# A change to a kernel

A Trainium2 kernel in raw Bass. Each change is traced through the code before it is run; then its result is given, and at the end why.

## The inputs

The reference program's inputs, by name, type and shape:

~~~text
L0_attn_x: float32 [2, 1024, 128]
L0_attn_in_proj_w: float32 [512, 128]
L0_attn_conv_w: float32 [256, 1, 3]
L0_attn_conv_b: float32 [256]
L0_attn_x_proj_w: float32 [96, 256]
L0_attn_dt_proj_w: float32 [256, 64]
L0_attn_dt_proj_b: float32 [256]
L0_attn_D_param: float32 [256]
L0_attn_out_proj_w: float32 [128, 256]
L0_ffn_w_gate: float32 [352, 128]
L0_ffn_w_up: float32 [352, 128]
L0_ffn_w_down: float32 [128, 352]
L1_attn_W_kv_down: float32 [128, 128]
L1_attn_W_k_up: float32 [128, 128]
L1_attn_W_v_up: float32 [128, 128]
L1_attn_W_q: float32 [128, 128]
L1_attn_W_q_rope: float32 [128, 32]
L1_attn_W_k_rope: float32 [128, 32]
L1_attn_W_o: float32 [128, 128]
L1_ffn_w_up: float32 [512, 128]
L1_ffn_w_down: float32 [128, 512]
~~~

## The kernel

This version passes the check below. Parts that the changes do not touch are left out, as marked.

~~~python
import math
from contextlib import ExitStack
import concourse.bass as bass
from concourse import mybir
from concourse.alu_op_type import AluOpType as ALU
ACT = mybir.ActivationFunctionType
F32 = mybir.dt.float32
F16 = mybir.dt.float16
BF16 = mybir.dt.bfloat16
I32 = mybir.dt.int32
AX = mybir.AxisListType.X
P = 128
# ... lines 13 to 19 left out
ROPE, HD, NH, GH = 32, 8, 16, 4
SCORE_BANKS, MAX_BANKS, VALUE_BANK, SIDE_BANKS = (0, 1, 2), (3, 4), 5, (6, 7)
def attention_pieces(tiles):
    half = tiles // 2
    out = []
    for lo in (0, half):
        for kt in range(lo + half):
            first = max(kt, lo)
            out.append((kt, first * P, (lo + half - first) * P, lo // half))
    return out
def score_units(pieces):
    return [(p, list(range(h, h + BANK // w)))
            for p, (_, _, w, _) in enumerate(pieces) for h in range(0, GH, BANK // w)]
def maximum_units(tiles):
    out = []
    half = tiles // 2
    for part in (0, 1):
        for qt in range(half * part, tiles):
            first = half * P * part
            keys = min((qt + 1) * P - first, half * P)
            per = BANK // keys
            out += [(qt, list(range(h, h + per)), first, keys, part) for h in range(0, GH, per)]
    return out
def front_steps(b, tiles, cts):
    C = (0, 1)
    out = [("stats", "A", b, c) for c in C]
    for c in C:
        out += [("norm", "A", b, c), ("turn", "A", b, c)]
    if b == 0:
        out += [("mixer_weights",)]
    for ct in range(cts):
        out += [("xs", b, ct, c) for c in C]
    out += [("conv", b, ct) for ct in range(cts)]
    out += [("z", b, ct, c) for ct in range(cts) for c in C]
    out += [("logit", b, c) for c in C]
    if b == 0:
        out += [("fp4_quant", n) for n in range(3)]
    out += [("drive", b, ct) for ct in range(cts)]
    out += [("scan", b, ct) for ct in range(cts)]
    out += [("glu", b, ct) for ct in range(cts)]
    if b == 0:
        out += [("fp4_turn", n) for n in range(3)]
    out += [("skip", b, ct) for ct in range(cts)]
    out += [("mix", b, c) for c in C]
    out += [("stats", "B", b, c) for c in C]
    for c in C:
        out += [("norm", "B", b, c), ("qx", b, c, 0), ("qx", b, c, 1), ("turn", "B", b, c)]
    for j in range(tiles // 2 + 1):
        if j < tiles // 2:
            out += [("gu", b, 2 * j), ("gu", b, 2 * j + 1), ("qh", b, j, 0)]
        if j:
            out += [("hq", b, 2 * j - 2), ("hq", b, 2 * j - 1)]
        if j < tiles // 2:
            out += [("qh", b, j, 1)]
        if j:
            out += [("down", b, 2 * j - 2), ("down", b, 2 * j - 1)]
        if j < tiles // 2:
            out += [("qh", b, j, 2)]
    if b == 0:
        out += [("rope_weights",)]
    out += [("stats", "C", b, c) for c in C]
    for c in C:
        out += [("norm", "C", b, c), ("turn", "C", b, c)]
    for c in C:
        out += [("ckv", b, c), ("q", b, c), ("k", b, c), ("rope", b, c), ("rope_split", b, c), ("v", b, c)]
    return out
def ternary_steps(b, tiles):
    C = (0, 1)
    out = []
    if b == 0:
        out += [("ternary_alpha",)] + [("ternary_quant", k, part) for k in (0, 1) for part in (0, 1)]
    out += [("stats", "D", b, c) for c in C] + [("norm", "D", b, c) for c in C] + [("rms", b, c) for c in C]
    for c in C:
        out += [("rescale", b, c), ("turn", "D", b, c)]
    for n in range(tiles + 2):
        if n < tiles:
            out += [("up", b, n)]
        if 1 <= n <= tiles:
            out += [("hidden", b, n - 1)]
        if n >= 2:
            out += [("down2", b, n - 2)]
# ... lines 101 to 159 stand in the diff
        return [step + (0,), step + (1,)]
    if step[0] == "mixer_weights":
        return [step + (n,) for n in range(4)]
    if step[0] == "ternary_quant":
        return [step] if step[2] else []
    single = ("turn", "xs", "z", "logit", "mix", "hq", "down", "ckv", "q", "k", "rope", "v", "up", "hidden", "fp4_turn",
              "ternary_alpha", "attn_turn", "attn_out")
    return [step] if step[0] in single else []
def place_banks(steps, B):
    last = max(n for n, s in enumerate(steps) if s[0] == "weigh")
    first = min(n for n, s in enumerate(steps) if s[0] == "max")
    everything = tuple(range(8))
    bank, k = {}, 0
    for n, s in enumerate(steps):
        for u in filled_banks(s):
            ring = everything if n < first else SIDE_BANKS
            if n > last:
                ring = everything[:6]
            elif s[0] in ("up", "hidden") or (s[0] == "turn" and s[1] == "D"):
                ring = SIDE_BANKS[:1]
            bank[u] = ring[k % len(ring)]
            k += 1
    return bank
def two_layer_program(nc, x_in, in_proj_w, conv_w, conv_b, x_proj_w, dt_proj_w, dt_proj_b, D_param,
                      out_proj_w, w_gate, w_up4, w_down4, W_kv_down, W_k_up, W_v_up, W_q, W_q_rope,
                      W_k_rope, W_o, w_up, w_down, rotary, out):
    B, T, D = x_in.shape
    TB = T // P
    TH = TB // 2
    E = in_proj_w.shape[0] // 2
    CT = E // P
    R = dt_proj_w.shape[1]
    NI = w_gate.shape[0]
    F = w_up.shape[0]
    FT = F // P
    SCALE = 1.0 / math.sqrt(HD + ROPE)
    G = NH // GH
    KR = 3 * ROPE + 3 * HD
    VS = HD + 1
    PIECES = attention_pieces(TB)
    SCORES = score_units(PIECES)
    MAXIMA = maximum_units(TB)
    NP, NS, NM = len(PIECES), len(SCORES), len(MAXIMA)
    STEPS = schedule(B, TB, CT, G, PIECES, SCORES, NM)
    BANKS = place_banks(STEPS, B)
    KPARTS = [(k, min(P, NI - k)) for k in range(0, NI, P)]
    scores_until = lambda p: sum(u[0] <= p for u in SCORES)
    half_end = [max(p for p in range(NP) if PIECES[p][3] == h) for h in (0, 1)]
    assert T == 2 * BANK and D == P and len(KPARTS) == 3
# ... lines 209 to 215 stand in the diff
    def norm_seq(stage, b, c):
        return 2 * b + c if stage == "B" else 2 * B + 2 * b + c
    with ExitStack() as ctx:
        def sb(name, shape, dt=F32):
            return ctx.enter_context(nc.sbuf_tensor(name, shape, dt))
        def sem(name):
            return ctx.enter_context(nc.semaphore(name))
        bank = [ctx.enter_context(nc.psum_tensor(f"bank{i}", [P, BANK], F32)) for i in range(8)]
        x = sb("x", [P, B * TB, D])
        xn = [sb(f"xn{b}", [P, TB, D]) for b in range(B)]
        xT = [sb(f"xT{b}", [P, T]) for b in range(B)]
        ident = sb("ident", [P, P])
        identb = sb("identb", [P, P], BF16)
        mask_qk = sb("mask_qk", [P, P], BF16)
        mask_kq = sb("mask_kq", [P, P], BF16)
        zerob = sb("zerob", [P, P], BF16)
        zerof = sb("zerof", [P, P])
        meanmat = sb("meanmat", [P, P])
        onesmat = sb("onesmat", [P, P])
        half_neg = sb("half_neg", [P, TH])
        half_pos = sb("half_pos", [P, TH])
        probs = [sb(f"probs{i}", [P, GH, BANK]) for i in range(2)]
        raw = probs[0][:].rearrange("p h q -> p (h q)")
        in_raw = raw[:, 0:2 * E].rearrange("p (n d) -> p n d", d=D)
        out_raw = raw[:, 2 * E:3 * E]
        wgu_raw = raw[:, 3 * E:3 * E + 6 * D].rearrange("p (i n d) -> p i n d", i=2, d=D)
        wd_raw = raw[:, 3 * E + 6 * D:3 * E + 6 * D + NI]
        winT = sb("winT", [P, 2 * E])
        woutT = sb("woutT", [P, CT, D])
        cw = sb("cw", [P, CT, 3])
        cb = sb("cb", [P, CT])
        dpar = sb("dpar", [P, CT])
        dtb = sb("dtb", [P, CT])
        dtw = sb("dtw", [P, CT, R])
        xpw = sb("xpw", [R, E])
        meanw = sb("meanw", [R, 1])
        gbias = sb("gbias", [P, 1])
        ngbias = sb("ngbias", [P, 1])
        vrep = sb("vrep", [P, CT, P])
        xs = sb("xs", [P, CT, T + 2])
        xc = sb("xc", [P, CT, T])
        sz = sb("sz", [P, CT, T])
        gate = sb("gate", [P, T])
        ungate = sb("ungate", [P, T])
        drive = sb("drive", [P, CT, T])
# ... lines 261 to 268 left out
        binv = sb("binv", [P, QN // BLOCK])
        sgate = [sb(f"sgate{i}", [P, NI]) for i in range(2)]
        hprod = [sb(f"hprod{i}", [P, 2, NI]) for i in range(2)]
        hqT = [sb(f"hqT{i}", [P, 3, P]) for i in range(2)]
        wq = sb("wq", [P, D])
        wkd = sb("wkd", [P, D])
        wku = sb("wku", [P, D])
        wvu = sb("wvu", [P, D])
        wo = sb("wo", [P, D])
        wrope = sb("wrope", [P, 2, 2, ROPE])
        cossin = sb("cossin", [P, T])
        ckvT = sb("ckvT", [P, T])
        split = sb("split", [P, 4, T], F16)
        rsum = sb("rsum", [2 * ROPE, BANK])
        rot = sb("rot", [2 * ROPE, BANK])
        rsplit = [sb(f"rsplit{b}", [2 * ROPE, 2, T], F16) for b in range(B)]
        Qs = [sb(f"Qs{i}", [P, GH, T], F16) for i in range(2)]
        Ks = [sb(f"Ks{i}", [P, GH, T], F16) for i in range(2)]
        vaug = [sb(f"vaug{b}", [P, TB * NH * VS + 32]) for b in range(B)]
        mx = [sb(f"mx{i}", [P, GH, TB]) for i in range(2)]
        my = [sb(f"my{i}", [P, GH, TH]) for i in range(2)]
        negm = [sb(f"negm{i}", [GH * TB, P], F16) for i in range(2)]
        oT = [sb(f"oT{i}", [P, BANK]) for i in range(2)]
        rden = sb("rden", [P, TH, GH])
        wt_raw = [sb(f"wt_raw{k}", [P, F]) for k in range(2)]
        tern = sb("tern", [P, F])
        tneg = sb("tneg", [P, F])
        wupT = sb("wupT", [P, F])
        wdnT = sb("wdnT", [P, FT, D])
        hg = [xs[:, 0, i * F:(i + 1) * F] for i in range(2)]
        hT = [xs[:, 1, i * F:(i + 1) * F].rearrange("p (n k) -> p n k", k=P) for i in range(2)]
        junk = sb("junk", [P, F])
        asum = sb("asum", [P, 2])
        thr = sb("thr", [P, 4])
        ssq = sb("ssq", [P, TB])
        rms = sb("rms", [P, TB])
        rinv = sb("rinv", [P, TB])
        ss2 = sb("ss2", [P, TB])
        rms2 = sb("rms2", [P, TB])
        rinv2 = sb("rinv2", [P, TB])
        bst = [sb(f"bst{i}", [P, TH, 6]) for i in range(2)]
# ... lines 310 to 316 stand in the diff
        s_load = {n: sem("load_" + n) for n in n_load}
        (s_ident, s_ones, s_pad, s_stats, s_rstd, s_norm, s_xn, s_xnT, s_xT) = map(
            sem, ("ident", "ones", "pad", "stats", "rstd", "norm", "xn", "xnT", "xT"))
        (s_wprep, s_wcopied, s_vrep, s_xs, s_raw, s_xc, s_z, s_sz, s_logit, s_gates, s_drive, s_scan, s_glu, s_y, s_mix,
         s_x1) = map(sem, ("wprep", "wcopied", "vrep", "xs", "raw", "xc", "z", "sz", "logit", "gates", "drive", "scan",
                           "glu", "y", "mix", "x1"))
        (s_w4, s_w4T, s_w4c, s_gu, s_sg, s_hp, s_hq, s_hqT, s_hqc, s_dn, s_x2) = map(
            sem, ("w4", "w4T", "w4c", "gu", "sg", "hp", "hq", "hqT", "hqc", "dn", "x2"))
        (s_wrope, s_qps, s_qhi, s_qlo, s_kps, s_khi, s_klo, s_ckv, s_ckvT, s_rps, s_rturn, s_rope, s_vps, s_v, s_stored) = map(
            sem, ("wrope", "qps", "qhi", "qlo", "kps", "khi", "klo", "ckv", "ckvT", "rps", "rturn", "rope", "vps", "v", "stored"))
        s_slot = [sem(f"slot{i}") for i in range(2)]
        (s_mps, s_mx, s_m, s_mT, s_negm, s_mrow, s_sps, s_exp, s_pv, s_oT, s_ops, s_attn, s_aTps, s_aT, s_wops, s_x3) = map(
            sem, ("mps", "mx", "m", "mT", "negm", "mrow", "sps", "exp", "pv", "oT", "ops", "attn", "aTps", "aT", "wops", "x3"))
        (s_asum, s_alpha, s_thr, s_tern, s_tT, s_tc, s_ssq, s_rms, s_up, s_gelu, s_ss2, s_hTps, s_hT, s_dn2, s_rms2, s_x4,
         s_out) = map(sem, ("asum", "alpha", "thr", "tern", "ternT", "ternc", "ssq", "rms", "up", "gelu", "ss2", "hTps", "hT",
                            "dn2", "rms2", "x4", "out"))
        s_own = {e: sem("own_" + e) for e in ("dve", "act", "pool")}
        def linker(eng, name):
            n = [0]
            def link(ins):
                n[0] += 1
                ins.then_inc(s_own[name], 1)
                eng.wait_ge(s_own[name], n[0])
            return link
        def loaded(eng, name):
            eng.wait_ge(s_load[name], 16 * n_load[name])
        def run(parts):
            for name, *args in STEPS:
                if name in parts:
                    parts[name](*args)
        block = ctx.enter_context(nc.Block())
        @block.sync
        def _(sp):
            sp.dma_start(x[:, 0:TH, :], x_dram[:, 0:TH, :]).then_inc(s_load["x0"], 16)
            sp.dma_start(x[:, TH:TB, :], x_dram[:, TH:TB, :]).then_inc(s_load["x1"], 16)
            by_tile = lambda v: v.rearrange("(n p) -> p n", p=P)
            for dst, src in ((in_raw, in_proj_w.rearrange("(n p) d -> p n d", p=P)), (cw[:], conv_w.rearrange("(n p) a k -> p n (a k)", p=P)),
                             (cb[:], by_tile(conv_b)), (dpar[:], by_tile(D_param)), (dtb[:], by_tile(dt_proj_b)),
                             (dtw[:], dt_proj_w.rearrange("(n p) r -> p n r", p=P)), (xpw[:], x_proj_w[0:R, :]), (out_raw, out_proj_w)):
                sp.dma_start(dst, src, allow_slow_non_contiguous=True).then_inc(s_load["mixer"], 16)
            sp.wait_ge(s_pad, 1)
            for i, w in enumerate((w_gate, w_up4)):
                sp.dma_start(wgu_raw[:, i, 0:2, :], w[0:2 * P, :].rearrange("(n p) d -> p n d", p=P)).then_inc(s_load["fp4"], 16)
                sp.dma_start(wgu_raw[0:NI - 2 * P, i, 2, :], w[2 * P:NI, :]).then_inc(s_load["fp4"], 16)
            sp.dma_start(wd_raw, w_down4).then_inc(s_load["fp4"], 16)
            for dst, src in ((wq[:], W_q), (wkd[:], W_kv_down), (wku[:], W_k_up), (wvu[:], W_v_up), (wo[:], W_o), (cossin[:], rotary),
                             (wrope[:, 0, 0, :], W_q_rope), (wrope[:, 1, 0, :], W_k_rope)):
                sp.dma_start(dst, src).then_inc(s_load["att"], 16)
            sp.dma_start(x[:, TB:2 * TB, :], x_dram[:, TB:2 * TB, :]).then_inc(s_load["x2"], 16)
# ... lines 366 to 389 stand in the diff
            for i in range(B * G):
                if i == 0:
                    load_slot(1)
                sp.wait_ge(s_negm, i + 1)
                sp.dma_start(Qs[i % 2][KR:KR + 1, :, :], negm[i % 2][:]).then_inc(s_mrow, 16)
                if 1 <= i and i + 1 < B * G:
                    if (i + 1) % G == 0:
                        store_split((i + 1) // G)
                    load_slot(i + 1)
            for h in range(2 * B):
                sp.wait_ge(s_x4, h + 1)
                sp.dma_start(out_dram[:, h * TH:(h + 1) * TH, :], x[:, h * TH:(h + 1) * TH, :]).then_inc(s_out, 16)
            sp.wait_ge(s_out, 16 * 2 * B)
        @block.gpsimd
        def _(pool):
            link = linker(pool, "pool")
            nc.gpsimd.memset(zerof[:], 0.0)
            link(nc.gpsimd.memset(zerob[:], 0.0))
            nc.gpsimd.affine_select(out=ident[:], in_=zerof[:], compare_op=ALU.not_equal, fill=1.0, base=0,
                                    pattern=[[-1, P]], channel_multiplier=1).then_inc(s_ident, 1)
            nc.gpsimd.memset(half_neg[:], -0.5)
            nc.gpsimd.memset(half_pos[:], 0.5)
            nc.gpsimd.memset(meanmat[:], 1.0 / E)
            nc.gpsimd.memset(onesmat[:], 1.0)
            nc.gpsimd.memset(xs[:, :, 0:1], 0.0)
            link(nc.gpsimd.memset(xs[:, :, T + 1:T + 2], 0.0))
            link(nc.gpsimd.memset(wgu_raw[64:P, :, 2, :], 0.0))
            pool.sem_inc(s_pad, 1)
            def rest_of_constants():
                nc.gpsimd.affine_select(out=identb[:], in_=zerob[:], compare_op=ALU.not_equal, fill=1.0, base=0,
                                        pattern=[[-1, P]], channel_multiplier=1)
                nc.gpsimd.affine_select(out=mask_qk[:], in_=zerob[:], compare_op=ALU.is_ge, fill=MASKED, base=0,
                                        pattern=[[-1, P]], channel_multiplier=1)
                link(nc.gpsimd.affine_select(out=mask_kq[:], in_=zerob[:], compare_op=ALU.is_ge, fill=MASKED, base=0,
                                             pattern=[[1, P]], channel_multiplier=-1))
                for i in range(2):
                    link(nc.gpsimd.memset(Ks[i][96:P, :, :], 1.0))
                for b in range(B):
                    ins = nc.gpsimd.memset(vaug[b][:], 1.0)
                ins.then_inc(s_ones, 1)
            def stats(stage, b, c):
# ... lines 431 to 436 left out
            def turn(stage, b, c):
                if (stage, b, c) == ("A", 0, 1):
                    rest_of_constants()
            def rms_of(b, c):
                n = 2 * b + c
                v = rms[:, c * TH:(c + 1) * TH]
# ... lines 443 to 445 left out
            def finish(b, c):
# ... lines 447 to 450 left out
            def drive_of(b, ct):
# ... lines 452 to 455 left out
                nc.gpsimd.tensor_tensor(drive[:, ct, :], ungate[:], xc[:, ct, :], ALU.mult).then_inc(s_drive, 1)
            def glu(b, ct):
# ... lines 458 to 461 left out
                nc.gpsimd.tensor_tensor(drive[:, ct, :], drive[:, ct, :], sz[:, ct, :], ALU.mult).then_inc(s_glu, 1)
            run(dict(stats=stats, turn=turn, rms=rms_of, finish=finish, drive=drive_of, glu=glu))
        @block.scalar
        def _(act):
            def half(c):
                return slice(c * BANK, (c + 1) * BANK)
            def turn(stage, b, c):
                n = seq(stage, b, c)
                act.wait_ge(s_xnT, n + 1)
                nc.scalar.copy(xT[b][:, half(c)], bank[BANKS["turn", stage, b, c]][:]).then_inc(s_xT, 1)
# ... lines 472 to 481 left out
            def xs_of(b, ct, c):
                src = bank[BANKS["xs", b, ct, c]]
# ... lines 484 to 488 left out
                nc.scalar.copy(xs[:, ct, 1 + c * BANK:1 + (c + 1) * BANK], src[:]).then_inc(s_raw, 1)
            def z_of(b, ct, c):
                act.wait_ge(s_z, 4 * b + 2 * ct + c + 1)
                if b:
                    act.wait_ge(s_glu, CT * b)
                nc.scalar.activation(sz[:, ct, half(c)], bank[BANKS["z", b, ct, c]][:], ACT.Silu).then_inc(s_sz, 1)
            def logit(b, c):
                src = bank[BANKS["logit", b, c]]
                act.wait_ge(s_logit, 2 * b + c + 1)
                if b:
                    act.wait_ge(s_scan, CT * b)
                nc.scalar.activation(gate[:, half(c)], src[:], ACT.Sigmoid, bias=gbias[:])
                nc.scalar.activation(ungate[:, half(c)], src[:], ACT.Sigmoid, bias=ngbias[:], scale=-1.0).then_inc(s_gates, 1)
            def fp4_turn(n):
                src = bank[BANKS["fp4_turn", n]]
                act.wait_ge(s_w4T, n + 1)
                if n < 2:
                    nc.scalar.copy(wguT[:, n, :], src[:, 0:NI]).then_inc(s_w4c, 1)
                else:
                    nc.scalar.copy(wdT[:, 0:2, :], src[:, 0:2 * P].rearrange("p (n d) -> p n d", d=D))
                    nc.scalar.copy(wdT[0:NI - 2 * P, 2, :], src[0:NI - 2 * P, 2 * P:3 * P]).then_inc(s_w4c, 1)
            def gu(b, t):
                i = b * TB + t
                act.wait_ge(s_gu, i + 1)
                if i >= 2:
                    act.wait_ge(s_hp, i - 1)
                nc.scalar.activation(sgate[i % 2][:], bank[BANKS["gu", b, t, 0]][:, 0:NI], ACT.Silu).then_inc(s_sg, 1)
            def hq(b, t):
                i = b * TB + t
                src = bank[BANKS["hq", b, t]]
                act.wait_ge(s_hqT, i + 1)
                if i >= 2:
                    act.wait_ge(s_dn, i - 1)
                nc.scalar.copy(hqT[i % 2][:, 0:2, :], src[:, 0:2 * P].rearrange("p (n d) -> p n d", d=P))
                nc.scalar.copy(hqT[i % 2][0:NI - 2 * P, 2, :], src[0:NI - 2 * P, 2 * P:3 * P]).then_inc(s_hqc, 1)
            def ckv(b, c):
                act.wait_ge(s_ckv, 2 * b + c + 1)
                if b:
                    act.wait_ge(s_vps, 2 * b)
                nc.scalar.copy(ckvT[:, half(c)], bank[BANKS["ckv", b, c]][:]).then_inc(s_ckvT, 1)
            def high(name, ready, n, done):
# ... lines 530 to 536 stand in the diff
                act.wait_ge(s_vps, 2 * b + c + 1)
                act.wait_ge(s_ones, 1)
                dst = vaug[b][:, 0:TB * NH * VS].rearrange("p (k h c) -> p k h c", k=TB, c=VS)
                nc.scalar.copy(dst[:, c * TH:(c + 1) * TH, :, 0:HD],
                               bank[BANKS["v", b, c]][:].rearrange("p (k h d) -> p k h d", k=TH, d=HD)).then_inc(s_v, 1)
            def max_rows(i):
                act.wait_ge(s_mT, i + 1)
                if i >= 2:
                    act.wait_ge(s_mrow, 16 * (i - 1))
                nc.scalar.mul(negm[i % 2][:], bank[MAX_BANKS[0]][0:GH * TB, 0:P], -1.0).then_inc(s_negm, 1)
            def score(i, u):
                p, heads = SCORES[u]
                n = NP * i + p
                w = PIECES[p][2]
                act.wait_ge(s_sps, NS * i + u + 1)
                if n >= 2:
                    act.wait_ge(s_pv, n - 1)
                h0, nh = heads[0], len(heads)
                src = bank[SCORE_BANKS[(NS * i + u) % 3]][:, 0:nh * w].rearrange("p (h q) -> p h q", q=w)
                nc.scalar.activation(probs[n % 2][:, h0:h0 + nh, 0:w], src, ACT.Exp, scale=SCALE).then_inc(s_exp, 1)
            def take(i, h):
                act.wait_ge(s_pv, NP * i + half_end[h] + 1)
                if i >= 1:
                    act.wait_ge(s_ops, 2 * (i - 1) + h + 1)
                nc.scalar.copy(oT[h][:], bank[VALUE_BANK][:]).then_inc(s_oT, 1)
            def attn_turn(b, c):
                act.wait_ge(s_aTps, 2 * b + c + 1)
                nc.scalar.copy(xT[b][:, half(c)], bank[BANKS["attn_turn", b, c]][:]).then_inc(s_aT, 1)
            def ternary_alpha():
                act.wait_ge(s_alpha, 1)
                src = bank[BANKS["ternary_alpha",]]
                nc.scalar.mul(thr[:, 0:2], src[:, 0:2], 0.5 / (F * D))
                nc.scalar.mul(thr[:, 2:4], src[:, 0:2], -0.5 / (F * D)).then_inc(s_thr, 1)
            def ternary_quant(k, part):
                if part:
                    act.wait_ge(s_tT, k + 1)
                    src = bank[BANKS["ternary_quant", k, 1]]
                    nc.scalar.copy(wdnT[:].rearrange("p n d -> p (n d)") if k else wupT[:], src[:]).then_inc(s_tc, 1)
            def rms_of(b, c):
                act.wait_ge(s_norm, norm_seq("D", b, c) + 1)
                if b:
# ... lines 578 to 582 left out
            def up(b, t):
# ... lines 584 to 589 left out
                nc.scalar.activation(hg[i % 2], bank[BANKS["up", b, t]][:], ACT.Gelu).then_inc(s_gelu, 1)
# ... lines 591 to 594 left out
            run(dict(turn=turn, mixer_weights=mixer_weights, xs=xs_of, z=z_of, logit=logit, fp4_turn=fp4_turn, gu=gu, hq=hq,
                     ckv=ckv, q=high("q", s_qps, 0, s_qhi), k=high("k", s_kps, 2, s_khi), v=values, max_rows=max_rows,
                     score=score, take=take, attn_turn=attn_turn, ternary_alpha=ternary_alpha, ternary_quant=ternary_quant,
                     rms=rms_of, up=up))
        @block.vector
        def _(dve):
            link = linker(dve, "dve")
            xtiles = lambda b, c: x[:, b * TB + c * TH:b * TB + (c + 1) * TH, :]
            def stats(stage, b, c):
# ... lines 604 to 606 left out
                elif stage == "B":
# ... lines 608 to 618 left out
            def norm(stage, b, c):
# ... lines 620 to 631 left out
            def conv(b, ct):
                dve.wait_ge(s_raw, 4 * b + 2 * ct + 2)
                link(nc.vector.scalar_tensor_tensor(out=xc[:, ct, :], in0=xs[:, ct, 0:T], scalar=cw[:, ct, 0:1],
                                                    in1=xc[:, ct, :], op0=ALU.mult, op1=ALU.add))
                nc.vector.scalar_tensor_tensor(out=xc[:, ct, :], in0=xs[:, ct, 2:T + 2], scalar=cw[:, ct, 2:3],
                                               in1=xc[:, ct, :], op0=ALU.mult, op1=ALU.add).then_inc(s_xc, 1)
            def drive_of(b, ct):
# ... lines 639 to 642 left out
                nc.vector.tensor_tensor(drive[:, ct, :], ungate[:], xc[:, ct, :], ALU.mult).then_inc(s_drive, 1)
            def scan(b, ct):
                dve.wait_ge(s_drive, CT * b + ct + 1)
                nc.vector.tensor_tensor_scan(drive[:, ct, :], gate[:], drive[:, ct, :], 0.0, ALU.mult, ALU.add).then_inc(s_scan, 1)
            def glu(b, ct):
# ... lines 648 to 651 left out
                nc.vector.tensor_tensor(drive[:, ct, :], drive[:, ct, :], sz[:, ct, :], ALU.mult).then_inc(s_glu, 1)
            def skip(b, ct):
                dve.wait_ge(s_glu, CT * b + ct + 1)
                nc.vector.scalar_tensor_tensor(out=xc[:, ct, :], in0=xc[:, ct, :], scalar=dpar[:, ct:ct + 1],
                                               in1=drive[:, ct, :], op0=ALU.mult, op1=ALU.add).then_inc(s_y, 1)
            def residual(name, filled, done):
                def part(b, c):
                    dve.wait_ge(filled, 2 * b + c + 1)
                    v = xtiles(b, c)
                    nc.vector.tensor_tensor(v, v, bank[BANKS[name, b, c]][:].rearrange("p (n d) -> p n d", d=D), ALU.add).then_inc(done, 1)
                return part
# ... lines 663 to 672 left out
            def q_round(dst, n, done):
                link(nc.vector.tensor_tensor(qr[:, 0:n], qa[:, 0:n], qm[:, 0:n], ALU.add))
                link(nc.vector.tensor_tensor(qr[:, 0:n], qr[:, 0:n], qm[:, 0:n], ALU.subtract))
                nc.vector.tensor_tensor(blocks(dst), blocks(qr[:, 0:n]), spread_out(bscale, n), ALU.mult).then_inc(done, 1)
            def fp4_quant(n):
# ... lines 678 to 681 left out
                size = 3 * D if n < 2 else NI
                q_scale(v, size)
                q_step(size)
                q_round(v, size, s_w4)
                dve.wait_ge(s_w4, n + 1)
            def qx(b, c, part):
                v = xn[b][:, c * TH:(c + 1) * TH, :].rearrange("p n d -> p (n d)")
                n = seq("B", b, c)
                if part == 0:
                    dve.wait_ge(s_norm, norm_seq("B", b, c) + 1)
# ... lines 692 to 696 left out
            def gu(b, t):
# ... lines 698 to 702 left out
                nc.vector.tensor_tensor(hprod[j % 2][:, i % 2, :], sgate[i % 2][:], bank[BANKS["gu", b, t, 1]][:, 0:NI], ALU.mult).then_inc(s_hp, 1)
            def qh(b, j, part):
                J = b * TH + j
                v = hprod[J % 2][:].rearrange("p n d -> p (n d)")
                if part == 0:
                    dve.wait_ge(s_hp, 2 * J + 2)
                    q_scale(v, 2 * NI)
                elif part == 1:
# ... lines 711 to 714 left out
            def down(b, t):
                i = b * TB + t
                dve.wait_ge(s_dn, i + 1)
                nc.vector.tensor_tensor(x[:, i, :], x[:, i, :], bank[BANKS["down", b, t]][:, 0:D], ALU.add).then_inc(s_x2, 1)
            def rope_weights():
                loaded(dve, "att")
                h = ROPE // 2
                nc.vector.tensor_scalar(wrope[:, :, 1, 0:h], wrope[:, :, 0, h:ROPE], -1.0, None, ALU.mult)
                nc.vector.tensor_copy(wrope[:, :, 1, h:ROPE], wrope[:, :, 0, 0:h]).then_inc(s_wrope, 1)
            def low(name, n, high_done, done):
                def part(b, c):
                    h = slice(c * BANK, (c + 1) * BANK)
                    dve.wait_ge(high_done, 2 * b + c + 1)
                    nc.vector.tensor_tensor(split[:, n + 1, h], bank[BANKS[name, b, c]][:], split[:, n, h], ALU.subtract).then_inc(done, 1)
                return part
            H2 = 2 * ROPE
            def rope(b, c):
                h = slice(c * BANK, (c + 1) * BANK)
                src = bank[BANKS["rope", b, c]]
# ... lines 734 to 738 left out
            def rope_split(b, c):
# ... lines 740 to 742 left out
                link(nc.vector.tensor_copy(rsplit[b][:, 0, h], rsum[:]))
                nc.vector.tensor_tensor(rsplit[b][:, 1, h], rsum[:], rsplit[b][:, 0, h], ALU.subtract).then_inc(s_rope, 1)
            def maximum(i, j):
                qt, heads, _, keys, part = MAXIMA[j]
# ... lines 747 to 749 left out
                src = bank[MAX_BANKS[j % 2]][:, 0:len(heads) * keys].rearrange("p (h k) -> p h k", k=keys)
                h0, h1 = heads[0], heads[-1] + 1
                dst = my[i % 2][:, h0:h1, qt - TH] if part else mx[i % 2][:, h0:h1, qt]
                nc.vector.tensor_reduce(dst, src, AX, ALU.max).then_inc(s_mx, 1)
            def max_rows(i):
# ... lines 755 to 757 left out
            def ops(i, h):
                b, g = divmod(i, G)
                dve.wait_ge(s_ops, 2 * i + h + 1)
                o = bank[MAX_BANKS[h]][:].rearrange("p (n h c) -> p n h c", h=GH, c=32)
                link(nc.vector.reciprocal(rden[:], o[:, :, :, HD]))
                dst = xn[b][:, h * TH:(h + 1) * TH, GH * HD * g:GH * HD * (g + 1)].rearrange("p n (h c) -> p n h c", c=HD)
                nc.vector.tensor_tensor(dst, o[:, :, :, 0:HD], rden[:][:, :, :, None].broadcast_to((P, TH, GH, HD)),
                                        ALU.mult).then_inc(s_attn, 1)
                dve.wait_ge(s_attn, 2 * i + h + 1)
            def ternary_alpha():
# ... lines 768 to 771 left out
            def ternary_quant(k, part):
                w = wt_raw[k][:]
                if part == 0:
# ... lines 775 to 780 left out
            def rescale(b, c):
# ... lines 782 to 784 left out
                link(nc.vector.reciprocal(rinv[:, c * TH:(c + 1) * TH], rms[:, c * TH:(c + 1) * TH]))
# ... lines 786 to 788 left out
            def hidden(b, t):
# ... lines 790 to 793 left out
                nc.vector.tensor_copy(hT[i % 2], bank[BANKS["hidden", b, t]][:].rearrange("p (n k) -> p n k", k=P)).then_inc(s_hT, 1)
            def finish(b, c):
# ... lines 796 to 804 left out
            run(dict(stats=stats, norm=norm, mixer_weights=mixer_weights, conv=conv, drive=drive_of, scan=scan, glu=glu, skip=skip,
                     mix=residual("mix", s_mix, s_x1), fp4_quant=fp4_quant, qx=qx, gu=gu, qh=qh, down=down, rope_weights=rope_weights,
                     q=low("q", 0, s_qhi, s_qlo), k=low("k", 2, s_khi, s_klo), rope=rope, rope_split=rope_split, max=maximum,
                     max_rows=max_rows, ops=ops, attn_out=residual("attn_out", s_wops, s_x3), ternary_alpha=ternary_alpha,
                     ternary_quant=ternary_quant, rescale=rescale, hidden=hidden, finish=finish))
        @block.tensor
        def _(pe):
# ... lines 812 to 821 left out
            def turns(dst, srcs):
                for t, src in enumerate(srcs):
                    ins = nc.tensor.transpose(dst[:, t * P:(t + 1) * P], src, ident[:])
                return ins
            def turn(stage, b, c):
                n = seq(stage, b, c)
                pe.wait_ge(s_xn, n + 1)
                dst = claim(BANKS["turn", stage, b, c], s_xT, n + 1)
# ... lines 830 to 847 left out
            def in_proj(name, offset, filled, consumed):
                def part(b, ct, c):
# ... lines 850 to 854 left out
                return part
            def logit(b, c):
                pe.wait_ge(s_xc, CT * (b + 1))
                pe.wait_ge(s_vrep, 1)
                dst = claim(BANKS["logit", b, c], s_gates, 2 * b + c + 1)
# ... lines 860 to 862 left out
            def mix(b, c):
                pe.wait_ge(s_y, CT * (b + 1))
                pe.wait_ge(s_wcopied, 2)
                dst = claim(BANKS["mix", b, c], s_x1, 2 * b + c + 1)
# ... lines 867 to 871 left out
            def fp4_turn(n):
                pe.wait_ge(s_w4, n + 1)
                dst = claim(BANKS["fp4_turn", n], s_w4c, n + 1)
                for m, (k0, k) in enumerate(KPARTS):
# ... lines 876 to 880 left out
            def gu(b, t):
                i = b * TB + t
                pe.wait_ge(s_xT, seq("B", b, t // TH) + 1)
                pe.wait_ge(s_w4c, 2)
                for k in range(2):
                    dst = claim(BANKS["gu", b, t, k], s_hp, i + 1)
                    ins = mm(dst[:, 0:NI], xT[b][:, t * P:(t + 1) * P], wguT[:, k, :])
                ins.then_inc(s_gu, 1)
            def hq(b, t):
                i = b * TB + t
                pe.wait_ge(s_hq, i // 2 + 1)
                dst = claim(BANKS["hq", b, t], s_hqc, i + 1)
                for m, (k0, k) in enumerate(KPARTS):
                    ins = nc.tensor.transpose(dst[0:k, m * P:(m + 1) * P], hprod[i // 2 % 2][:, i % 2, k0:k0 + k], ident[:])
                ins.then_inc(s_hqT, 1)
            def down(b, t):
# ... lines 897 to 899 left out
                dst = claim(BANKS["down", b, t], s_x2, i + 1)
                for m, (k0, k) in enumerate(KPARTS):
                    ins = mm(dst[:, 0:D], hqT[i % 2][0:k, m, :], wdT[0:k, m, :], m == 0, m == 2)
                ins.then_inc(s_dn, 1)
            def project(name, weight, filled, consumed):
                def part(b, c):
# ... lines 906 to 914 left out
                return part
            def rope(b, c):
                pe.wait_ge(s_wrope, 1)
                pe.wait_ge(s_ckvT, 2 * b + c + 1)
                dst = claim(BANKS["rope", b, c], s_rturn, 2 * b + c + 1)
                for turned in range(2):
                    for k, src in enumerate((xT[b], ckvT)):
                        r = ROPE * (2 * turned + k)
                        ins = mm(dst[r:r + ROPE, :], wrope[:, k, turned, :], src[:, half(c)])
# ... lines 924 to 931 left out
            def maximum(i, j):
                s = i % 2
                qt, heads, k0, keys, _ = MAXIMA[j]
                if j == 0:
                    pe.wait_ge(s_slot[s], slot_dmas(i))
                dst = claim(MAX_BANKS[j % 2], s_mx, NM * i + j + 1)
                diag = k0 + keys == (qt + 1) * P
                for n, h in enumerate(heads):
                    o = dst[:, n * keys:(n + 1) * keys]
                    ins = mm(o, Qs[s][0:KR, h, qt * P:(qt + 1) * P], Ks[s][0:KR, h, k0:k0 + keys], True, not diag)
# ... lines 942 to 944 left out
            def max_rows(i):
                pe.wait_ge(s_m, i + 1)
                dst = claim(MAX_BANKS[0], s_negm, i + 1)
                nc.tensor.transpose(dst[0:GH * TB, 0:P], mx[i % 2][:].rearrange("p h t -> p (h t)"), ident[:]).then_inc(s_mT, 1)
            def score(i, u):
                s = i % 2
                p, heads = SCORES[u]
# ... lines 952 to 957 left out
                for m, h in enumerate(heads):
                    o = dst[:, m * w:(m + 1) * w]
                    ins = mm(o, Ks[s][0:KR + 1, h, kt * P:(kt + 1) * P], Qs[s][0:KR + 1, h, q0:q0 + w], True, not diag)
# ... lines 961 to 963 left out
            def weigh(i, p):
                b, g = divmod(i, G)
                kt, q0, w, h2 = PIECES[p]
                pe.wait_ge(s_exp, NS * i + scores_until(p))
                pe.wait_ge(s_v, 2 * b + kt // TH + 1)
                if kt == 0:
                    claim(VALUE_BANK, s_oT, 2 * i + h2 + 1)
                q = q0 - h2 * BANK
                for h in range(GH):
                    v0 = (kt * NH + GH * g + h) * VS
                    ins = mm(bank[VALUE_BANK][32 * h:32 * h + 32, q:q + w], vaug[b][:, v0:v0 + 32], probs[(NP * i + p) % 2][:, h, 0:w],
                             kt == 0, p == half_end[h2])
                ins.then_inc(s_pv, 1)
            def ops(i, h):
# ... lines 978 to 980 left out
            def attn_turn(b, c):
                pe.wait_ge(s_attn, 2 * G * (b + 1))
                dst = claim(BANKS["attn_turn", b, c], s_aT, 2 * b + c + 1)
                turns(dst, [xn[b][:, c * TH + t, :] for t in range(TH)]).then_inc(s_aTps, 1)
            def attn_out(b, c):
                pe.wait_ge(s_aT, 2 * b + c + 1)
                dst = claim(BANKS["attn_out", b, c], s_x3, 2 * b + c + 1)
# ... lines 988 to 991 left out
            def ternary_alpha():
                pe.wait_ge(s_asum, 1)
                dst = claim(BANKS["ternary_alpha",], s_thr, 1)
                mm(dst[:, 0:2], onesmat[:], asum[:]).then_inc(s_alpha, 1)
            def ternary_quant(k, part):
                if part:
                    pe.wait_ge(s_tern, k + 1)
                    dst = claim(BANKS["ternary_quant", k, 1], s_tc, k + 1)
                    turns(dst, [wt_raw[k][:, n * P:(n + 1) * P] for n in range(FT)]).then_inc(s_tT, 1)
            def up(b, t):
# ... lines 1002 to 1004 left out
                dst = claim(BANKS["up", b, t], s_gelu, i + 1)
                mm(dst[:], xT[b][:, t * P:(t + 1) * P], wupT[:]).then_inc(s_up, 1)
            def hidden(b, t):
                i = b * TB + t
                pe.wait_ge(s_gelu, i + 1)
                dst = claim(BANKS["hidden", b, t], s_hT, i + 1)
                turns(dst, [hg[i % 2][:, n * P:(n + 1) * P] for n in range(FT)]).then_inc(s_hTps, 1)
            def down2(b, t):
# ... lines 1013 to 1022 left out
            run(dict(turn=turn, mixer_weights=mixer_weights, xs=in_proj("xs", 0, s_xs, s_raw), z=in_proj("z", E, s_z, s_sz),
                     logit=logit, mix=mix, fp4_turn=fp4_turn, gu=gu, hq=hq, down=down, ckv=project("ckv", wkd, s_ckv, s_ckvT),
                     q=project("q", wq, s_qps, s_qlo), k=project("k", wku, s_kps, s_klo), rope=rope, v=values, max=maximum,
                     max_rows=max_rows, score=score, weigh=weigh, ops=ops, attn_turn=attn_turn, attn_out=attn_out,
                     ternary_alpha=ternary_alpha, ternary_quant=ternary_quant, up=up, hidden=hidden, down2=down2))
# ... lines 1028 to 1031 left out
def rotary_table(T):
    import numpy as np
    inv = np.float32(1.0) / np.float32(10000.0) ** (np.arange(0, ROPE, 2, dtype=np.float32) / np.float32(ROPE))
    freqs = np.outer(inv.astype(np.float32), np.arange(T, dtype=np.float32)).astype(np.float32)
    return np.concatenate([np.cos(freqs)] * 4 + [np.sin(freqs)] * 4, axis=0).astype(np.float32)
def kernel(**inputs):
# ... lines 1038 to 1042 left out
    for name in _INS:
        a = np.ascontiguousarray(inputs[name])
        arrays[name + "_dram"] = a
        args.append(nc.dram_tensor(name + "_dram", a.shape, mybir.dt.from_np(a.dtype), kind="ExternalInput").ap())
# ... lines 1047 to 1049 left out
    args.append(nc.dram_tensor("rotary_dram", table.shape, F32, kind="ExternalInput").ap())
    args.append(nc.dram_tensor("out_dram", shape, F32, kind="ExternalOutput").ap())
# ... lines 1052 to 1054 left out
~~~

## The check

Each version is built for the chip and then run in the instruction-level simulator with its race detector on. The run must end, and the outputs must be finite and agree with the reference within bounds. A version can fail by a data race, a semaphore race, a deadlock, NaN or inf, wrong values, a read of memory that it has not written, or a refusal by the build. The simulator fills memory that was never written with NaN and refuses most reads of bytes that still belong to an earlier tile.

## Change 1, to the kernel above

~~~diff
--- before.py
+++ after.py
@@ -101,59 +101,51 @@
             if (n - 1) % (tiles // 2) == 0:
                 out += [("finish", b, (n - 2) // (tiles // 2))]
     return out
-SHARE = (4, 4, 2, 2, 2, 2, 2, 2, 2, 2, 4, 4)
-MAX_FIRST, MAX_END = 2, 10
-def spread(steps, slots):
-    total = sum(SHARE[s % len(SHARE)] for s in slots)
-    put, done = {}, 0
-    for s in slots:
-        upto = done + SHARE[s % len(SHARE)]
-        put[s] = steps[len(steps) * done // total:len(steps) * upto // total]
-        done = upto
+LENGTHS = dict(stats=12, norm=9, turn=8, xs=12, conv=23, z=12, logit=13, drive=12, scan=12, glu=12, skip=12, mix=10, qx=16, gu=10,
+               qh=16, hq=6, down=5, ckv=9, q=9, k=9, v=6, rope=14, rope_split=12, rms=8, rescale=8, ternary_alpha=14,
+               ternary_quant=12, up=14, hidden=6, down2=9, finish=10)
+MAX_SPAN = (0.08, 0.88)
+FRONT_END, TERNARY_SPAN = -0.35, (0.4, 0.0)
+def spread(steps, first, end):
+    total = sum(LENGTHS[s[0]] for s in steps)
+    put, done = [], 0
+    for s in steps:
+        put.append((first + (end - first) * done / total, s))
+        done += LENGTHS[s[0]]
     return put
 def schedule(B, tiles, cts, groups, pieces, units, n_max):
     n = len(pieces)
     ends = [max(p for p in range(n) if pieces[p][3] == h) for h in (0, 1)]
-    out = front_steps(0, tiles, cts)
-    side = spread(front_steps(1, tiles, cts), range(n * groups))
-    side.update(spread(ternary_steps(0, tiles), range(n * (groups + 1) + 6, n * (2 * groups + 1))))
-    pending = None
-    def weigh():
-        nonlocal pending
-        if pending is not None:
-            out.append(("weigh",) + pending)
-            if pending[1] in ends:
-                out.append(("take", pending[0], ends.index(pending[1])))
-        pending = None
-    def attn_end(b):
-        return [("attn_turn", b, 0), ("attn_turn", b, 1)], [("attn_out", b, 0), ("attn_out", b, 1)]
-    for i in range(-1, B * groups):
-        more = i + 1 < B * groups
+    last = B * groups
+    put = spread(front_steps(1, tiles, cts), -1, groups + FRONT_END)
+    put += spread(ternary_steps(0, tiles), groups + TERNARY_SPAN[0], last + TERNARY_SPAN[1])
+    size = 2 * len(units)
+    for i in range(last):
+        at = 0
         for p in range(n):
-            if p == MAX_END and more:
-                out.append(("max_rows", i + 1))
-            if i >= 1 and p == 2:
-                out.append(("ops", i - 1, 1))
-            if i >= 1 and i % groups == 0 and p in (3, 4):
-                out += attn_end(i // groups - 1)[p - 3]
-            if i >= 0 and p == ends[0] + 3:
-                out.append(("ops", i, 0))
             mine = [u for u in range(len(units)) if units[u][0] == p]
-            work = side.get((i + 1) * n + p, [])
-            for k in (0, 1):
-                out += work[len(work) * k // 2:len(work) * (k + 1) // 2]
-                if i >= 0:
-                    out += [("score", i, u) for u in mine[len(mine) * k // 2:len(mine) * (k + 1) // 2]]
-                if more:
-                    lo, hi = (min(max(2 * p + k + e - 2 * MAX_FIRST, 0), 2 * (MAX_END - MAX_FIRST)) for e in (0, 1))
-                    out += [("max", i + 1, j) for j in range(*(n_max * v // (2 * (MAX_END - MAX_FIRST)) for v in (lo, hi)))]
-            weigh()
-            if i >= 0:
-                pending = (i, p)
-    weigh()
-    out.append(("ops", B * groups - 1, 1))
-    for part in attn_end(B - 1):
-        out += part
+            for u in mine:
+                put.append((i + at / size, ("score", i, u)))
+                at += 2
+            after = [u for u in range(len(units)) if units[u][0] == p + 1]
+            lag = i + (at + 2 * len(after) - 1) / size
+            put.append((lag, ("weigh", i, p)))
+            if p in ends:
+                h = ends.index(p)
+                put.append((lag, ("take", i, h)))
+                if i * 2 + h < 2 * last - 1:
+                    put.append((lag + 6 / size, ("ops", i, h)))
+        for j in range(n_max):
+            put.append((i - 1 + MAX_SPAN[0] + (MAX_SPAN[1] - MAX_SPAN[0]) * j / n_max, ("max", i, j)))
+        put.append((i - 1 + MAX_SPAN[1] + 0.01, ("max_rows", i)))
+    for b in range(B - 1):
+        for part in (0, 1):
+            put.append(((b + 1) * groups + 0.15 + 0.04 * part, ("attn_turn", b, part)))
+            put.append(((b + 1) * groups + 0.18 + 0.04 * part, ("attn_out", b, part)))
+    put.sort(key=lambda v: v[0])
+    out = front_steps(0, tiles, cts) + [v[1] for v in put]
+    out.append(("ops", last - 1, 1))
+    out += [(name, B - 1, part) for name in ("attn_turn", "attn_out") for part in (0, 1)]
     return out + ternary_steps(1, tiles)
 def filled_banks(step):
     if step[0] == "gu":
@@ -209,7 +201,7 @@
     def seq(stage, b, c):
         return 6 * b + 2 * "ABC".index(stage) + c if stage != "D" else 12 + 2 * b + c
     def slot_dmas(i):
-        loads = [12 if g % G < 2 else 6 for g in range(i % 2, i + 1, 2)]
+        loads = [8 if g % G < 2 else 2 for g in range(i % 2, i + 1, 2)]
         return 16 * sum(loads)
     def down_bank(b, c):
         return SIDE_BANKS[1] if b == 0 else SIDE_BANKS[c]
@@ -310,7 +302,7 @@
         mv = [sb(f"mv{i}", [P, TH, 2]) for i in range(2)]
         veps = [sb(f"veps{i}", [P, TH]) for i in range(2)]
         rstd = [sb(f"rstd{i}", [P, TH]) for i in range(2)]
-        scratch = nc.dram_tensor("split_scratch", (B, 4, P, T), F16, kind="Internal").ap()
+        scratch = nc.dram_tensor("split_scratch", (B, 2, NH, 3, HD, T), F16, kind="Internal").ap()
         x_dram = x_in.rearrange("b (n p) d -> p (b n) d", p=P)
         out_dram = out.rearrange("b (n p) d -> p (b n) d", p=P)
         n_load = {"x0": 1, "x1": 1, "x2": 1, "mixer": 8, "fp4": 5, "att": 8, "tern": 2}
@@ -366,24 +358,24 @@
             sp.dma_start(wt_raw[0][:].rearrange("p (n d) -> p n d", d=D), w_up.rearrange("(n p) d -> p n d", p=P)).then_inc(s_load["tern"], 16)
             sp.dma_start(wt_raw[1][:], w_down).then_inc(s_load["tern"], 16)
             def store_split(b):
-                for n, done in enumerate((s_qhi, s_qlo, s_khi, s_klo)):
+                for n, done, places in ((0, s_qhi, (0, 1)), (1, s_qlo, (2,)), (2, s_khi, (0, 2)), (3, s_klo, (1,))):
                     sp.wait_ge(done, 2 * b + 2)
-                    sp.dma_start(scratch[b, n], split[:, n, :]).then_inc(s_stored, 16)
+                    for k in places:
+                        sp.dma_start(scratch[b, n // 2, :, k], split[:, n, :]).then_inc(s_stored, 16)
             def load_slot(i):
                 b, g = divmod(i, G)
                 s = i % 2
-                sp.wait_ge(s_stored, 64 * (b + 1))
                 sp.wait_ge(s_rope, 2 * b + 2)
                 if i >= 2:
                     sp.wait_ge(s_sps, NS * (i - 1))
-                heads = [scratch[b, n].rearrange("(h d) t -> d h t", d=HD)[:, GH * g:GH * g + GH, :] for n in range(4)]
-                parts = ((Qs[s], rsplit[b][0:ROPE], heads[0:2], (0, 0, 1)), (Ks[s], rsplit[b][ROPE:2 * ROPE], heads[2:4], (0, 1, 0)))
-                for slot, rope, head, order in parts:
-                    for k, n in enumerate(order):
-                        if g < 2:
+                if g < 2:
+                    for slot, rope, order in ((Qs[s], rsplit[b][0:ROPE], (0, 0, 1)), (Ks[s], rsplit[b][ROPE:2 * ROPE], (0, 1, 0))):
+                        for k, n in enumerate(order):
                             sp.dma_start(slot[ROPE * k:ROPE * (k + 1), :, :], rope[:, n:n + 1, :].broadcast_to((ROPE, GH, T))).then_inc(s_slot[s], 16)
-                        r = 3 * ROPE + HD * k
-                        sp.dma_start(slot[r:r + HD, :, :], head[n]).then_inc(s_slot[s], 16)
+                sp.wait_ge(s_stored, 96 * (b + 1))
+                for k, slot in enumerate((Qs[s], Ks[s])):
+                    src = scratch[b, k].rearrange("h k d t -> (k d) h t")[:, GH * g:GH * g + GH, :]
+                    sp.dma_start(slot[3 * ROPE:KR, :, :], src).then_inc(s_slot[s], 16)
             sp.wait_ge(s_ones, 1)
             store_split(0)
             load_slot(0)
@@ -530,7 +522,7 @@
                 def part(b, c):
                     act.wait_ge(ready, 2 * b + c + 1)
                     if b:
-                        act.wait_ge(s_stored, 64 * b)
+                        act.wait_ge(s_stored, 96 * b)
                     nc.scalar.copy(split[:, n, half(c)], bank[BANKS[name, b, c]][:]).then_inc(done, 1)
                 return part
             def values(b, c):
~~~

### Trace

1. Hunks in order.
 - Scheduler: `SHARE`, `MAX_FIRST` and `MAX_END` go. `LENGTHS`, `MAX_SPAN`, `FRONT_END` and `TERNARY_SPAN` come in. `spread` now gives each of its steps a time, and `schedule` sorts the steps in `put` by time. This touches the order of steps on PE, ACT and DVE, and the bank rings of `place_banks`.
 - `slot_dmas`: 12/6 becomes 8/2 (`s_slot`).
 - `scratch`: shape becomes (B, 2, NH, 3, HD, T), in DRAM.
 - `store_split` and `load_slot`: six stores per batch, one load of 24 rows for each of Q and K, and the `s_stored` wait moved and set to 96.
 - `high`: its wait becomes `96 * b`.

2. Sizes. `T == 2 * BANK` and a bank holds 512 fp32 values, so T=1024, TB=8 and TH=4. G=16/4=4. The output loop and the two batch loads fit B=2.
 - `attention_pieces(8)` gives 4+8=12 pieces with widths 512, 384, 256, 128, then 512 five times, then 384, 256, 128. `ends` is [3, 11].
 - Score units per piece are 4, 4, 2, 1, 4, 4, 4, 4, 4, 4, 2, 1, so NS=38 and `size`=76.
 - Maximum units are 1+2+4·6=27 and 1+2+4+4=11, so NM=38.

3. DMA counts. `places` holds 2+1+2+1=6 entries, so each batch adds 96 to `s_stored`. Both `sp.wait_ge(s_stored, 96 * (b + 1))` and `act.wait_ge(s_stored, 96 * b)` match this total. In `load_slot`, g<2 gives 2·3 rope DMAs plus 2, which is 8, and otherwise 2. This matches `8 if g % G < 2 else 2`. The counts close.

4. Layout. Does each row of the slot get the right half? The old orders were Q (0,0,1) and K (0,1,0), where 0 is high and 1 is low. The new places put Q high at 0 and 1, Q low at 2, K high at 0 and 2, and K low at 1, which is the same. `"h k d t -> (k d) h t"` merges k (stride 8·T) with d (stride T, count 8), a uniform step over 24 rows. The destination `slot[3 * ROPE:KR]` is rows 96 to 119, also 24, with partitions in dim 0 as the Trainium skill's SBUF page requires. All three k of each tensor are written before the 96 is met. Stores pair (16, 8, 1024) with (128, 1024), equal in element count. The kernel already makes such an unequal-shape copy with `Qs[...][KR:KR+1, :, :]` from `negm` (32×128). This closes.

5. Is the rope load safe ahead of the `s_stored` wait? It reads `rsplit[b]`, covered by `sp.wait_ge(s_rope, 2 * b + 2)`, and overwrites a slot covered by `sp.wait_ge(s_sps, NS * (i - 1))`. Both still come first. It closes.

6. Order of score, weigh and take. Score u of head group i sits at i+2u/76. `weigh(i,0)` has at=8 and 4 units after it, so 15/76. Piece 2's first score is at 16/76 and needs `s_pv` for piece 0, which has already been issued. Piece 3: at=22, 22+8-1=29, and `take(i,0)` shares 29/76, appended after its weigh. Pieces 10 and 11: 74+2-1=75 and 76-1=75, a tie. The sort is stable, so weigh 10, weigh 11 and `take(i,1)` keep their order. `weigh(i,4)`, at 37/76, claims `VALUE_BANK` after that first take. This closes.

7. `ops`. `ops(i,0)` is at i+35/76 and `ops(i,1)` at i+81/76, that is i+1+5/76. `take(i+1,0)` at i+1+29/76 waits for `s_ops` 2i+1, issued earlier. `take(i+1,1)` at i+1+75/76 waits for 2i+2, also issued earlier. The last `ops(7,1)` is excluded by `i * 2 + h < 2 * last - 1` (15<15 is false) and is appended once. It closes.

8. Maxima for the first groups. `max(i, j)` runs from i-1+0.08 and `max_rows(i)` is at i-1+0.89, before `score(i,0)` at i. `load_slot(2)` waits for `s_sps` 38, met by the scores of group 0, which are placed below time 1, while `max(2,0)` is at 1.08. For groups 0 to 3 the data belong to batch 0, whose front precedes the whole sorted list. These close.

9. Group 4 is the first of batch 1. Does batch 1's front end before `max(4,0)`? That step is at 4-1+0.08=3.08. The front runs from -1 to `groups + FRONT_END` = 4-0.35 = 3.65, a span of 4.65.

10. Lengths of `front_steps(1, 8, 2)` (CT=2 is taken from waits such as `4 * b + 2 * ct + c + 1`):
 - stats A 24, norm and turn A 34, xs 48, conv 46, z 48, logit 26: 226.
 - drive, scan, glu and skip 24 each: 322. mix 20: 342.
 - stats B 24, then 2·(9+32+8)=98: 464.
 - gu 80, qh 192, hq 48, down 40: 824.
 - stats C 24, norm and turn C 34: 882.
 - the last loop 2·(9+9+9+14+12+6)=118: 1000.

 So `ckv(1,0)` is at -1+4.65·0.882=3.101, `q(1,0)` at 3.143, `q(1,1)` at -1+4.65·0.950=3.418, and `rope(1,1)` at -1+4.65·0.968=3.501. All of these are later than 3.08.

11. The chain on PE. Each engine walks `for name, *args in STEPS`, so PE meets `max(4,0)` before `ckv(1,0)`, `q(1,1)` and `rope(1,1)`. At j==0 it executes `pe.wait_ge(s_slot[s], slot_dmas(i))`. For i=4, groups 0, 2 and 4 give 8+2+8=18, so the value is 288. Slots 0 and 2 supply only 160.

12. Can SP supply the other 128? At i=3 it calls `store_split(1)`, which first waits `s_qhi >= 4`, then `load_slot(4)`, which waits `s_rope >= 4`. The fourth `s_qhi` increment is ACT's copy for `q(1,1)`, after PE's matmuls for that step. Those stand behind the blocked wait on PE. `s_rope` 4 likewise needs `rope_split(1,1)`, which follows PE's `rope(1,1)`. No other printed line loads slot 4, and the omitted PE lines cannot move `q(1,1)` ahead of `max(4,0)` in `STEPS`. The cycle is PE `max(4,0)` → SP `load_slot(4)` / `store_split(1)` → ACT `q(1,1)` → PE `q(1,1)`.

13. Could the margin be an artefact of the lengths? Even if `ckv` fell before 3.08, `q(1,1)` at 3.418 and `rope(1,1)` at 3.501 miss by more than 0.3. The removed code spread this front over slots 0 to 47, i.e. trips i=-1 to 2, while maxima of group 4 came in trip 3. So the old order held the dependency and the new one does not.

14. Remaining places. Ternary steps of batch 0 start at 4.4, after `attn_out(0,1)` at 4.22, and `ops(3,1)` at 4+5/76=4.066 precedes `attn_turn(0,0)` at 4.15. These orders are sound. Front steps placed before the first max (-0.92) use all eight banks, and `max` and `weigh` take their banks through `claim`, whose body is left out. Nothing printed there fails.

15. Weighing. The DMA relayout is consistent. The new step order puts `max(4,0)` ahead of the projections of batch 1 that fill its slot. The wait can never be met on any timing, and no earlier fault was found. The forecast is a deadlock at group 4, with PE on `s_slot[0]` and SP on `s_qhi`.

Verdict before the run: it deadlocks (chance of passing: 3 in 100).

### Result

The version deadlocked.

~~~text
DeadlockException: Deadlock detected!
simulate(): machine quiescent with 17 timeline(s) still parked — deadlock:
  core 0 I-129: parked on SemWait { wait: SyncWait { sync_type: semaphore, id: 145, ant_name: Some("qhi"), wait_mode: sem_ge_imm, wait_value: Some(4), wait_reg: None }, receive_overhead_ns: 0 }
  core 0 I-2695: parked on SemWait { wait: SyncWait { sync_type: semaphore, id: 160, ant_name: Some("mps"), wait_mode: sem_ge_imm, wait_value: Some(153), wait_reg: None }, receive_overhead_ns: 11 }
  core 0 I-288: parked on SemWait { wait: SyncWait { sync_type: semaphore, id: 110, ant_name: Some("stats"), wait_mode: sem_ge_imm, wait_value: Some(13), wait_reg: None }, receive_overhead_ns: 35 }
[cut]
~~~

## Trying a fix

Steps 11 and 12 found this. SP is parked on "qhi" 4 in `store_split(1)`. "mps" 153 is 4·38+1, DVE at `max(4,0)`. "stats" 13 is likely Pool waiting downstream. `FRONT_END` must put batch 1's projections before 3.08 without moving the maxima.

~~~diff
--- before.py
+++ after.py
@@ -106,5 +106,5 @@
                ternary_quant=12, up=14, hidden=6, down2=9, finish=10)
 MAX_SPAN = (0.08, 0.88)
-FRONT_END, TERNARY_SPAN = -0.35, (0.4, 0.0)
+FRONT_END, TERNARY_SPAN = -0.95, (0.4, 0.0)
 def spread(steps, first, end):
     total = sum(LENGTHS[s[0]] for s in steps)
~~~

The front now spans -1 to 3.05, so `q(1,1)` falls at 2.85, `rope_split(1,1)` at 2.98 and `v(1,1)` at 3.03, all before `max(4,0)` at 3.08. Counts and space stay unchanged, and ternary work still starts at 4.4. The remaining risk is a second fault in batch 1: the new layout, the side banks or a left-out wait that the deadlock hid. Chance of passing: 85 in 100.

The patched version passed the check.

The pass confirms the cause: with `FRONT_END` at -0.95 the front ends at 3.05, before `max(4,0)`, and the deadlock is gone. It is a cure that keeps the rest of the change. It gives up spreading batch 1's front up to 3.65. The last step that `load_slot(4)` needs is `rope_split(1,1)` at about 2.98, so the margin to 3.08 is about 0.1 and hangs on `LENGTHS`; `v(1,1)` does not feed that load. `MAX_SPAN` is another place to mend, by starting the maxima later; that was not run. The patched version was not run on a chip.

## Why change 1 failed

The deciding rule comes from the code: PE, ACT, DVE and Pool each walk `STEPS` in order, so a step whose part on one engine feeds, through other engines, a wait on that same engine has to stand before that wait in the list. Before the change, batch 1's front was spread over the trips that end ahead of group 4's maxima, which protected these lines.

A chip would hang too, since the waits are unsatisfiable on any timing; the Trainium skill's debugging page names such waits as a cause of hangs. The chip was not run.

The trace in hindsight. The forecast was right, by the real cause. Steps 9 to 12 decided it, and the recount bears their numbers out.

Step 14 passed over `claim` with its body left out, and step 4 leaned partly on an existing copy. The patched version has the same stores and loads, so its pass settles the doubt on step 4 for the simulator. It has the same `place_banks` too, but that function assigns the banks from the order of the steps, so the pass settles the doubt on step 14 only for the patched order.

To carry over. When a schedule is rebuilt by sorting steps on computed times, compute the time of the last producer of each cross-engine load and the first step that waits for it. If one in-order queue meets the wait before the step that feeds it through other engines, the kernel deadlocks.
